# A change to a kernel

A Trainium2 kernel in raw Bass. Each change is traced through the code before it is run; then its result is given, and at the end why.

## The inputs

The reference program's inputs, by name, type and shape:

~~~text
x: float32 [1250, 512]
src: int32 [41250]
dst: int32 [41250]
edge_attr_8: float32 [41250, 8]
L0_gnn_ln_g: float32 [512]
L0_gnn_ln_b: float32 [512]
L0_gnn_Wq: float32 [512, 512]
L0_gnn_bq: float32 [512]
L0_gnn_Wk: float32 [512, 512]
L0_gnn_bk: float32 [512]
L0_gnn_Wv: float32 [512, 512]
L0_gnn_bv: float32 [512]
L0_gnn_W1: float32 [512, 512]
L0_gnn_b1: float32 [512]
L0_gnn_W2: float32 [512, 512]
L0_gnn_b2: float32 [512]
L0_mix_Wq: float32 [512, 512]
L0_mix_bq: float32 [512]
L0_mix_Wk: float32 [512, 512]
L0_mix_bk: float32 [512]
L0_mix_Wv: float32 [512, 512]
L0_mix_bv: float32 [512]
L0_mix_Wp: float32 [512, 512]
L0_mix_bp: float32 [512]
~~~

## The kernel

This version passes the check below. Parts that the changes do not touch are left out, as marked.

~~~python
import concourse.bass as bass
from concourse import mybir
from contextlib import ExitStack
F32 = mybir.dt.float32
BF16 = mybir.dt.bfloat16
I32 = mybir.dt.int32
U32 = mybir.dt.uint32
ALU = mybir.AluOpType
ACT = mybir.ActivationFunctionType
AX = mybir.AxisListType
N, D, H = 1250, 512, 8
HD = D // H
E = 41250
P = 125
NT = N // P
T = E // P
KC = D // 128
# ... lines 18 to 20 left out
ROW = 2 + H
G = 3
SG = 15
NG = T // G
NS = T // SG
# ... lines 26 to 28 left out
HV = HD + 1
BIG = 3.0e38
# ... lines 31 to 37 left out
class Count:
    def __init__(self, eng, sem):
        self.eng, self.sem, self.n, self.adds = eng, sem, 0, 0
    def inc(self, instruction):
        instruction.then_inc(self.sem, 1)
        self.n = self.n + 1
        self.adds += 1
    def link(self, instruction):
        self.inc(instruction)
        self.eng.wait_ge(self.sem, self.n)
# ... lines 48 to 69 left out
def past(s, n):
    return s >= n if isinstance(s, int) else True
def gps_layer(nc, x, src, dst, w_edge, ln_g, ln_b, Wq, bq, Wk, bk, Wv, bv, W1, b1, W2, b2,
              mWq, mbq, mWk, mbk, mWv, mbv, mWp, mbp, out, dbg=None):
    ctx = ExitStack()
    with ctx:
        ctx.enter_context(nc.allow_non_contiguous_dma(reason="columns of biases; rows of edges"))
        def sb(name, shape, dt=F32):
            return ctx.enter_context(nc.sbuf_tensor(name, shape, dt))
        def sem(name):
            return ctx.enter_context(nc.semaphore(name))
        def dram(name, shape):
            return nc.dram_tensor(name, shape, F32).ap()
        sorted_rows = dram("sorted_rows", [E, ROW])
        score_tab = dram("score_tab", [N * N, H])
        prob_tab = dram("prob_tab", [N * N, H])
        sorted_probs = dram("sorted_probs", [E, H + 1])
        XN = sb("XN", [P, NT, D])
        V1 = sb("V1", [P, NT, H, HV])
        W = [sb(f"W{i}", [128, KC, D]) for i in range(3)]
        KQ = sb("KQ", [128, 10000])
        XR = sb("XR", [128, 15600])
        ident = sb("ident", [128, 128])
# ... lines 93 to 98 left out
        bias_row = [sb(f"bias_row{i}", [P, D]) for i in range(3)]
        cols = sb("cols", [128, 6, KC])
        qbias = sb("qbias", [128, KC])
        minus1 = sb("minus1", [128, 1])
        eps_c = sb("eps_c", [128, 1])
# ... lines 104 to 109 stand in the diff
        relu_out = sb("relu_out", [P, 2 * G, 128], BF16)
        rank = [sb(f"rank{i}", [P, G]) for i in range(2)]
# ... lines 112 to 115 left out
        mv = sb("mv", [P, 2])
        rstd = sb("rstd", [P, 2])
        ta = [sb(f"ta{i}", [P, D]) for i in range(2)]
        tb = [sb(f"tb{i}", [128, KC, 128]) for i in range(2)]
        tc = sb("tc", [P, D])
        payr = [sb(f"payr{i}", [P, SG, ROW]) for i in range(2)]
# ... lines 122 to 127 stand in the diff
        QT = KQ[:, 5000:10000].rearrange("p (k n) -> p k n", k=KC)
        QM = KT
        hist = XR[0:CAT, 0:HI * T].rearrange("p (h t) -> p h t", h=HI)
        hist_flat = XR[0:LO, 0:HI * T]
        cum = XR[0:LO, 3640:3640 + HI * T + 1]
        baseA = XR[0:CAT, 8192:8192 + HI * T // 2].bitcast(BF16).rearrange("p (h t) -> p h t", h=HI)
        baseB = XR[0:CAT, 10010:10010 + HI * T // 2].bitcast(BF16).rearrange("p (h t) -> p h t", h=HI)
        qz = [XR[:, 11832 + 1000 * i:12832 + 1000 * i].rearrange("p (k b n) -> p k b n", k=KC, b=2) for i in range(2)]
        stage = [XR[0:P, 4096 * i:4096 * i + 4096] for i in range(2)]
        rows = XR[0:P, 0:T * ROW].rearrange("p (t c) -> p t c", c=ROW)
        Z0 = T * ROW
        zc = [XR[0:P, Z0 + 2640 * i:Z0 + 2640 * (i + 1)] for i in range(4)]
        score = zc[0].rearrange("p (t h) -> p t h", h=H)
        F0 = Z0 + 2640 * 4
        entry = XR[0:P, Z0 + 2640 * 2:Z0 + 2640 * 2 + T * (H + 1)].rearrange("p (t c) -> p t c", c=H + 1)
        flag = [XR[0:P, F0 + T * i:F0 + T * (i + 1)] for i in range(5)]
        halo = sb("halo", [P, 2, 2])
# ... lines 145 to 148 left out
        carry_in = sb("carry_in", [P, 4, H])
        cT = sb("cT", [H, 3, 128])
        PT = [KQ[0:P, 0:10000].rearrange("p (t o h) -> p t o h", t=NT, h=H),
              XR[0:P, 0:10000].rearrange("p (t o h) -> p t o h", t=NT, h=H)]
        def kq(i, shape):
            a = KQ[0:shape[0], 5000 + 520 * i:5000 + 520 * i + 512]
            return a
        km = KQ[0:P, 5000:5512]
        mt = KQ[0:P, 5520:6032]
        me = KQ[0:P, 6040:6552]
        vm = KQ[0:P, 6560:7080].rearrange("p (h c) -> p h c", h=H)
# ... lines 160 to 165 stand in the diff
            "edges_loaded", "weights_loaded", "x_loaded", "biases_loaded", "mix_weights_loaded",
            "proj_loaded", "w12_loaded", "mix_biases_loaded"))
# ... lines 168 to 185 left out
        s_bse = sem("base_gathered")
# ... lines 187 to 190 left out
        s_qk = sem("qkv_ready")
        s_qe = sem("q_evacuated")
        s_ve = sem("kv_evacuated")
# ... lines 194 to 197 left out
        s_st = [sem(f"score_stored{i}") for i in range(2)]
# ... lines 199 to 204 left out
        s_drain = [sem(f"drained{i}") for i in range(2)]
        s_soft = sem("probs_ready")
# ... lines 207 to 209 left out
        s_thr = sem("thresholds_ready")
        s_feedC = [sem(f"feedC{i}") for i in range(2)]
# ... lines 212 to 217 stand in the diff
        s_mexp = sem("mix_exp_ready")
        s_mk = sem("mix_kv_ready")
# ... lines 220 to 248 left out
        wv = lambda a: a.rearrange("(k p) n -> p k n", p=128)
        colv = lambda a: a.rearrange("(k p) -> p k", p=128)
        @block.sync
        def _(sp):
            for i, a in enumerate((src, dst)):
                sp.dma_start(XR[0:110, 4000 + 375 * i:4375 + 375 * i].bitcast(I32).rearrange("p (b q) -> p b q", b=3),
                             a.rearrange("(b r q) -> r b q", r=110, q=P)).then_inc(s_ldE, 16)
# ... lines 256 to 263 stand in the diff
                if past(g, 2):
                    sp.wait_ge(s_Adone[half], (g + (-half)) * (8 * SG))
                sp.dma_start(payr[half][:, :, 2:ROW], w_tiles[:, bass.ds(g * SG, SG), :]).then_inc(s_feed[half], 16)
                sp.wait_ge(s_pos, (g + 1) * (SG // G))
                sp.dma_start(payr[half][:, :, 0:2], od[:, bass.ds(g * SG, SG), :]).then_inc(s_feed[half], 16)
                sp.dma_start(idxr[half][:, :], pos[:, bass.ds(g * SG, SG)]).then_inc(s_feed[half], 16)
            steps(sp, NS, 2)(feed_a)
            for half in range(2):
                sp.wait_ge(s_Adone[half], 16 * SG * (NS // 2))
                sp.wait_ge(s_st[half], 16 * 15)
            sp.dma_start(rows, sorted_rows.rearrange("(p t) c -> p t c", t=T)).then_inc(s_rows, 16)
            sr = sorted_rows.rearrange("(p t) c -> p t c", t=T)
            sp.dma_start(halo[1:P, 0, :], sr[0:P - 1, T - 1, 0:2]).then_inc(s_rows, 16)
            sp.dma_start(halo[0:P - 1, 1, :], sr[1:P, 0, 0:2]).then_inc(s_rows, 16)
            sp.wait_ge(s_idxB, 1)
            idxB = flag[4].bitcast(U32)
            def drain(half, g):
                sp.dma_start(score[:, bass.ds(g * SG, SG), :],
                             payr[half][:, :, :].rearrange("p t c -> p (t c)")[:, 0:SG * H].rearrange("p (t h) -> p t h", h=H)).then_inc(s_drain[half], 16)
            def feed_b(g, half):
                if past(g, 2):
                    sp.wait_ge(s_Bdone[half], (g + (-half)) * (8 * SG))
                    drain(half, g + (-2))
                sp.dma_start(idxr[half][:, :], idxB[:, bass.ds(g * SG, SG)]).then_inc(s_feedB[half], 16)
            steps(sp, NS, 2)(feed_b)
            for half in range(2):
                sp.wait_ge(s_Bdone[half], 16 * SG * (NS // 2))
                drain(half, NS - 2 + half)
            sp.wait_ge(s_soft, 1)
            sp.dma_start(sorted_probs.rearrange("(p t) c -> p t c", t=T), entry).then_inc(s_ent, 16)
            sp.wait_ge(s_ent, 16)
            p_tiles = sorted_probs.rearrange("(t q) c -> q t c", q=P)
            def feed_c(g, half):
                if past(g, 2):
                    sp.wait_ge(s_Cdone[half], (g + (-half)) * (8 * SG))
                sp.dma_start(payr[half][:, :, 0:H + 1], p_tiles[:, bass.ds(g * SG, SG), :]).then_inc(s_feedC[half], 16)
            steps(sp, NS, 2)(feed_c)
            for half in range(2):
                sp.wait_ge(s_Cdone[half], 16 * SG * (NS // 2))
            sp.wait_ge(s_out, 16 * NT)
            sp.wait_ge(s_zero, 16 * ZD)
        @block.gpsimd
        def _(pool):
            pool.memset(ident[:, :], 0.0).then_inc(s_const, 1)
# ... lines 308 to 313 left out
            pool.memset(V1[:, :, :, HD:HV], 1.0).then_inc(s_const, 1)
            pool.memset(halo[:, :, :], -1.0).then_inc(s_const, 1)
# ... lines 316 to 335 left out
            def scatter_rows(g, half, done):
                for k in range(SG):
                    pool.indirect_dma_start(out=sorted_rows, out_offset=bass.IndirectOffsetOnAxis(ap=idxr[half][:, k:k + 1], axis=0),
                                            in_=payr[half][:, k, :], in_offset=None).then_inc(done, 16)
            stream(s_feed, 48, s_Adone, scatter_rows)
            for half in range(2):
                pool.wait_ge(s_st[half], 16 * 15)
            def gather_scores(g, half, done):
                wait_apart(s_drain[half], (g + (-half)) * 8 if past(g, 2) else None)
                ring = payr[half][:, :, :].rearrange("p t c -> p (t c)")
                for k in range(SG):
                    pool.indirect_dma_start(out=ring[:, k * H:(k + 1) * H], out_offset=None, in_=score_tab,
                                            in_offset=bass.IndirectOffsetOnAxis(ap=idxr[half][:, k:k + 1], axis=0)).then_inc(done, 16)
            stream(s_feedB, 16, s_Bdone, gather_scores)
            pool.wait_ge(s_zero, 16 * ZD)
            def insert_probs(g, half, done):
                for k in range(SG):
                    pool.indirect_dma_start(out=prob_tab, out_offset=bass.IndirectOffsetOnAxis(ap=payr[half][:, k, H:H + 1].bitcast(U32), axis=0),
                                            in_=payr[half][:, k, 0:H], in_offset=None,
                                            bounds_check=N * N - 1, oob_is_err=False).then_inc(done, 16)
            stream(s_feedC, 16, s_Cdone, insert_probs)
        @block.scalar
        def _(act):
            ch = Count(act, s_a)
            zt = prob_tab.rearrange("(p z) h -> p (z h)", p=P)
            def clear_table(i):
                act.dma_start(zt[:, bass.ds(i * (ZR * ZC), ZR * ZC)].rearrange("p (r z) -> p r z", z=ZC),
                              zero[:, :].unsqueeze(1).to_broadcast([P, ZR, ZC])).then_inc(s_zero, 16)
            def hist_evac(g, u):
                act.wait_ge(s_catH, g + 1)
                act.activation(hist[0:LO, :, bass.ds(g * G, G)].rearrange("p h t -> p t h"),
                               bank[u][0:LO, 0:G * HI].rearrange("p (t h) -> p t h", t=G), ACT.Copy).then_inc(s_hist, 1)
            steps(act, NG, 4, head=6)(hist_evac)
            act.wait_ge(s_const, 10)
            def ranks(g, half):
                act.wait_ge(s_eq, g + 1)
                if past(g, 2):
                    act.wait_ge(s_pos, g + (-1))
                for k in range(G):
                    act.activation(relu_out[:, half * G + k, 0:P], bank[2 + half][0:P, k * 128:k * 128 + P], ACT.Relu,
# ... lines 376 to 382 stand in the diff
                act.activation(rstd[:, r:r + 1], mv[:, 1:2], ACT.Sqrt, bias=eps_c[0:P, :]).then_inc(s_sq, 1)
            def qkv(t, half):
                more = not (isinstance(t, int) and t == NT - 1)
# ... lines 386 to 392 stand in the diff
                if more:
                    root(t + 1, 0)
# ... lines 395 to 401 stand in the diff
                for i in range(1, R1):
                    ranks(*g(i))
# ... lines 404 to 410 stand in the diff
            def scores(t, half):
                for c, (d0, dn) in enumerate(DC):
# ... lines 413 to 415 left out
                    if past(t, 1) or c == 2:
                        act.wait_ge(s_st[ring], (t + (-half)) * 24 + 16 * ((half * 3 + c) // 2))
# ... lines 418 to 422 left out
                            ranks(t * R2 + (R0 + NT * R1 + i), i % 2)
                    act.wait_ge(s_sa, s * 4 + 4)
# ... lines 425 to 430 stand in the diff
                act.wait_ge(s_xsT, t + 1)
# ... lines 432 to 437 stand in the diff
                act.activation(me, me, ACT.Exp).then_inc(s_mexp, 1)
# ... lines 439 to 447 stand in the diff
                    act.wait_ge(s_my, t)
                act.activation(tb[0][:, :, 0:P], bank[4][:, :].rearrange("p (k n) -> p k n", k=KC)[:, :, 0:P], ACT.Copy).then_inc(s_moe, 1)
            steps(act, NT, 2)(mix2)
            act.wait_ge(s_mye, NT)
            act.dma_start(bias_row[0][:, :], b2.partition_broadcast(P)).then_inc(s_ldb2, 16)
            act.wait_ge(s_zm, 1)
            act.activation(zc[2], zc[2], ACT.Exp).then_inc(s_ex, 1)
            pt = prob_tab.rearrange("(t p o) h -> p t (o h)", p=P, o=N)
            act.wait_ge(s_thr, 1)
            act.wait_ge(s_ent, 16)
            def load_probs(c, half):
                counts = [act.value_load(thr[0:1, bass.ds(c, 1), k:k + 1].rearrange("p a b -> p (a b)"), min_val=1, max_val=8 * SG * NS)
                          for k in range(2)]
                for k in range(2):
                    act.wait_ge(s_Cdone[k], counts[k])
                if past(c, 2):
                    act.wait_ge(s_pv, c + (-1))
                act.dma_start(PT[half].rearrange("p t o h -> p t (o h)"), pt[:, :, bass.ds(c * (P * H), P * H)]).then_inc(s_ptl[half], 16)
            def store(c):
# ... lines 467 to 473 stand in the diff
                act.dma_start(tc[:, :], x[bass.ds(c * P, P), :]).then_inc(s_xrl, 16)
                act.wait_ge(s_vT, c + 1)
                act.activation(tb[0][:, :, 0:P], bank[2][:, :].rearrange("p (k n) -> p k n", k=KC)[:, :, 0:P], ACT.Copy).then_inc(s_vTe, 1)
                act.wait_ge(s_y1, c + 1)
                for m in range(KC):
                    act.activation(tb[1][:, m, 0:P], bank[3][:, m * 128:m * 128 + P], ACT.Identity,
# ... lines 480 to 485 stand in the diff
        @block.tensor
        def _(pe):
            mm = nc.tensor.matmul
            pe.wait_ge(s_const, 13)
            pe.wait_ge(s_cast, 1)
            for a in range(2):
                for b in range(3):
                    last = nc.tensor.transpose(bank[a][0:P, b * 128:b * 128 + 110],
                                               KQ[0:110, 375 * (3 * 0 + a) + b * P:375 * a + (b + 1) * P], ident[0:110, 0:110])
            last.then_inc(s_edT, 1)
            def histogram(g, u):
                pe.wait_ge(s_cat, g + 1)
                if past(g, 4):
                    pe.wait_ge(s_hist, g + (-3))
                for k in range(G):
                    last = mm(bank[u][0:LO, k * HI:(k + 1) * HI], cat[u][:, k, 0:LO], cat[u][:, k, LO:CAT], start=True, stop=True)
                last.then_inc(s_catH, 1)
            steps(pe, NG, 4, head=6)(histogram)
            pe.wait_ge(s_tot, 1)
            mm(bank[6][0:LO, 0:HI], tri[:, :], small[:, 0, :], start=True, stop=False)
            mm(bank[6][0:LO, 0:HI], ones[:, :], small[:, 1, :], start=False, stop=True).then_inc(s_start, 1)
            pe.wait_ge(s_base, 1)
            def transpose_cat(g, u):
                tr = bank[u % 2][0:CAT, 0:G * 64].bitcast(BF16).rearrange("p (k n) -> p k n", k=G)
                pe.wait_ge(s_cat, NG + g + 1)
                if past(g, 2):
# ... lines 512 to 515 left out
            def ranking(g, u):
                half = u % 2
                pe.wait_ge(s_catT, g + 1)
                if past(g, 2):
                    pe.wait_ge(s_rank, g * 3 + (-3))
                    pe.wait_ge(s_pos, g + (-1))
                for k in range(G):
                    eq = bank[2 + half][0:P, k * 128:k * 128 + P]
                    mm(eq, catT[half][:, k, 0:P], catT[half][:, k, 0:P], start=True, stop=False)
                    last = mm(eq, identb[0:P, 0:P], negtri[:, 0:P], start=False, stop=True)
                last.then_inc(s_eq, 1)
                for k in range(G):
                    b = bank[half][0:P, 256 + k * HI:256 + (k + 1) * HI]
                    mm(b, catT[half][:, k, 0:P], baseA[:, :, bass.ds(g * G + k, 1)], start=True, stop=False)
                    last = mm(b, catT[half][:, k, 0:P], baseB[:, :, bass.ds(g * G + k, 1)], start=False, stop=True)
                last.then_inc(s_bse, 1)
                if not isinstance(g, int) or g + 1 < NG:
                    transpose_cat(g + 1, (u + 1) % 4)
# ... lines 534 to 540 stand in the diff
                pe.wait_ge(s_xh, t + 1)
                if past(t, 1):
                    pe.wait_ge(s_x2, t * 4)
                for k in range(KC):
                    last = nc.tensor.transpose(bank[4][:, k * 128:k * 128 + P], ta[half][:, k * 128:(k + 1) * 128], ident[0:P, 0:P])
                last.then_inc(s_xhT, 1)
                rank_next(0)
# ... lines 548 to 567 stand in the diff
                    s = t * 3 + c
                    for h in range(H):
                        if past(t, 1) or c > 0 or h >= 4:
                            pe.wait_ge((s_sa, s_sd)[h % 2], s * 4 + (h // 2 - 1))
                        mm(bank[4 + h % 4][0:P, 0:dn], qz[half][:, h // 2, h % 2, :], KT[:, h // 2, d0:d0 + dn],
                           start=True, stop=True).then_inc(s_sc, 1)
                        if h % 4 == 3:
                            i = 2 * c + h // 4
                            ranking(t * R2 + (R0 + NT * R1 + i), (R0 + NT * R1 + R2 * half + i) % 4)
# ... lines 577 to 582 stand in the diff
            def mix1(t, half):
                pe.wait_ge(s_xs, t + 1)
                if past(t, 1):
                    pe.wait_ge(s_xnT, t)
# ... lines 587 to 592 stand in the diff
                for m in range(KC):
                    for k in range(KC):
                        last = mm(bank[1][:, m * 128:m * 128 + P], W[0][:, k, m * 128:(m + 1) * 128], tb[half][:, k, 0:P],
                                  start=(k == 0), stop=(k == KC - 1))
                last.then_inc(s_mp, 1)
                for j in range(1, 3):
# ... lines 599 to 604 stand in the diff
                for k in range(KC):
                    last = mm(bank[4 + k // 2][:, (k % 2) * 2 * HV:(k % 2 + 1) * 2 * HV], km[:, k * 128:(k + 1) * 128],
# ... lines 607 to 610 left out
            pe.wait_ge(s_ldwp, 16)
            def mix2(t, half):
                pe.wait_ge(s_qms, t + 1)
                if past(t, 1):
                    pe.wait_ge(s_mon, t)
                for k in range(KC):
                    last = mm(bank[2 + k // 2][0:P, (k % 2) * 2 * HV:(k % 2 + 1) * 2 * HV], qt[:, k, 0:P], kv[:, k, :, :], start=True, stop=True)
                last.then_inc(s_mo, 1)
                pe.wait_ge(s_mon, t + 1)
                if past(t, 1):
                    pe.wait_ge(s_moe, t)
                for k in range(KC):
                    last = nc.tensor.transpose(bank[4][:, k * 128:k * 128 + P], ta[0][:, k * 128:(k + 1) * 128], ident[0:P, 0:P])
                last.then_inc(s_moT, 1)
                pe.wait_ge(s_moe, t + 1)
                if past(t, 1):
                    pe.wait_ge(s_mye, t)
                for k in range(KC):
                    last = mm(bank[5][0:P, :], tb[0][:, k, 0:P], W[2][:, k, :], start=(k == 0), stop=(k == KC - 1))
# ... lines 630 to 632 left out
            for r in range(3):
                pe.wait_ge(s_cin, r + 1)
                nc.tensor.transpose(bank[6][0:H, 0:P], carry_in[:, 0, :], ident[0:P, 0:P])
                nc.tensor.transpose(bank[6][0:H, 128:128 + P], carry_in[:, 1, :], ident[0:P, 0:P]).then_inc(s_cT, 1)
                pe.wait_ge(s_co, r + 1)
                nc.tensor.transpose(bank[7][0:P, 0:H], cT[:, 2, 0:P], ident[0:H, 0:H]).then_inc(s_cb, 1)
# ... lines 639 to 670 left out
        def _(dve):
# ... lines 672 to 690 left out
            def build_cat(g, half):
# ... lines 692 to 695 left out
                v.tensor_tensor(cat[half][:, :, LO:CAT], hi_b.to_broadcast([P, G, HI]),
                                iota[:, 0:HI].unsqueeze(1).to_broadcast([P, G, HI]), ALU.is_equal).then_inc(s_cat, 1)
# ... lines 698 to 702 left out
            dve.wait_ge(s_hist, NG)
# ... lines 704 to 708 left out
            v.tensor_tensor(small[:, 0, :], cum1[:, :, T - 1], small[:, 1, :], ALU.subtract).then_inc(s_tot, 1)
# ... lines 710 to 714 left out
            v.tensor_tensor(baseB[0:LO, :, :], hist[0:LO, :, :], baseA[0:LO, :, :], ALU.subtract).then_inc(s_base, 1)
            def evacuate_catT(g, u):
                dve.wait_ge(s_trp, g + 1)
                if past(g, 2):
                    dve.wait_ge(s_bse, g + (-1))
                tr = bank[u % 2][0:CAT, 0:G * 64].bitcast(BF16).rearrange("p (k n) -> p k n", k=G)
                v.tensor_copy(catT[u % 2][:, :, 0:P], tr[:, :, 0:P]).then_inc(s_catT, 1)
            def position(g, u):
                dve.wait_ge(s_bse, g + 1)
                ch.link(v.tensor_tensor(sel[:, :, :], bank[u % 2][0:P, 256:256 + G * HI].rearrange("p (k h) -> p k h", k=G),
                                        cat[u][:, :, LO:CAT], ALU.mult))
                ch.link(v.tensor_reduce(sel1[:, :], sel[:, :, :], AX.X, ALU.add))
                dve.wait_ge(s_rank, g * 3 + 3)
                v.tensor_tensor(pos[:, bass.ds(g * G, G)], sel1[:, :], rank[u % 2][:, :], ALU.add).then_inc(s_pos, 1)
            def positions(g, u, between=None):
                known = isinstance(g, int)
                if past(g, 1):
                    position(g + (-1), (u - 1) % 4)
                    dve.wait_ge(s_pos, g)
                if not known or g + 2 < NG:
# ... lines 735 to 737 left out
                if not known or g + 1 < NG:
# ... lines 739 to 744 left out
            def wait_apart(semaphore, value):
                dve.wait_ge(semaphore, value)
                ch.inc(v.memset(idle[0:1, 1:2], 0.0))
            def normalize(dst_ap, src_ap, var_n):
                wait_apart(s_d, ch.n)
                ch.inc(v.bn_stats(stat[:, :], src_ap))
                wait_apart(s_d, ch.n)
                v.bn_aggr(mv[:, :], stat[:, :]).then_inc(s_var, 1)
                return var_n
            def finish_norm(dst_ap, src_ap, r, sq_n):
                dve.wait_ge(s_sq, sq_n)
# ... lines 756 to 762 stand in the diff
            def norm_again(t):
                ch.link(finish_norm(tile(t), tile(t), 0, t * 2 + 1))
                normalize(None, tile(t), None)
            def norm_done(t, half):
# ... lines 767 to 772 stand in the diff
                def second():
                    if more:
                        norm_again(t + 1)
                def third():
# ... lines 777 to 783 stand in the diff
                    norm_first(t + 1)
                positions(*g(0))
# ... lines 786 to 794 stand in the diff
            steps(dve, NT, 2, tail=2, chains=(ch,))(qkv)
            dve.wait_ge(s_qe, 4 * NT)
            def stage_q(t, half):
                if past(t, 2):
                    dve.wait_ge(s_sc, t * 24 + (-24))
                v.tensor_copy(qz[half][0:64, :, 0, :], QT[0:64, :, bass.ds(t * P, P)])
                v.tensor_copy(qz[half][64:128, :, 1, :], QT[64:128, :, bass.ds(t * P, P)]).then_inc(s_qs, 1)
            def scores(t, half):
                for c, (d0, dn) in enumerate(DC):
# ... lines 804 to 806 left out
                    if past(t, 1) or c == 2:
                        dve.wait_ge(s_st[ring], (t + (-half)) * 24 + 16 * ((half * 3 + c) // 2))
# ... lines 809 to 815 left out
                    if c == 1 and not (isinstance(t, int) and t == NT - 1):
# ... lines 817 to 819 left out
            position(NG - 1, (NG - 1) % 4)
            idxB = flag[4].bitcast(U32)
            dve.wait_ge(s_rows, 48)
            v.scalar_tensor_tensor(out=idxB, in0=rows[:, :, 0], scalar=float(N), in1=rows[:, :, 1], op0=ALU.mult, op1=ALU.add).then_inc(s_idxB, 1)
            for c in range(NT):
                ch.link(v.tensor_scalar(zc[1][:, 0:T], rows[:, :, 0], float((c + 1) * P), None, ALU.is_lt))
                ch.link(v.tensor_reduce(ends[:, 0, c:c + 1], zc[1][:, 0:T], AX.X, ALU.add))
            v.memset(idle[0:1, 1:2], 0.0).then_inc(s_cnt, 1)
            dve.wait_ge(s_end, 1)
            e0, e1, e2 = ends[0:1, 1, :], ends[0:1, 2, :], ends[0:1, 3, :]
            ch.link(v.tensor_scalar(e0, bank[6][0:1, 0:NT], float((P * SG - 1) // 2), 1.0 / (P * SG), ALU.add, ALU.mult))
            ch.link(v.tensor_scalar(e0, e0, RNE, None, ALU.add))
            ch.link(v.tensor_scalar(e0, e0, RNE, None, ALU.subtract))
            ch.link(v.tensor_scalar(e1, e0, 0.5, -0.25, ALU.mult, ALU.add))
            ch.link(v.tensor_scalar(e1, e1, RNE, None, ALU.add))
            ch.link(v.tensor_scalar(e1, e1, RNE, None, ALU.subtract))
            ch.link(v.tensor_tensor(e2, e0, e1, ALU.subtract))
            ch.link(v.tensor_scalar(thr[:, :, 0], e2, 16.0 * SG, 1.0, ALU.mult, ALU.max))
            v.tensor_scalar(thr[:, :, 1], e1, 16.0 * SG, 1.0, ALU.mult, ALU.max).then_inc(s_thr, 1)
            dve.wait_ge(s_ldbm, 48)
            ch.link(v.memset(kv[:, :, :, :], 0.0))
            ch.link(v.memset(vm[:, :, HD:HV], 1.0))
# ... lines 842 to 848 stand in the diff
                for m in range(KC):
                    last = v.tensor_scalar(qe[:, m, 0:P], bank[1][:, m * 128:m * 128 + P], cols[:, 4, m:m + 1], 0.0, ALU.add, ALU.min)
                last.then_inc(s_mmin, 1)
                for m in range(KC):
                    last = v.tensor_scalar(qt[:, m, 0:P], bank[1][:, m * 128:m * 128 + P], cols[:, 4, m:m + 1], 0.0, ALU.add, ALU.max)
                ch.link(last)
                dve.wait_ge(s_mexp, t * 2 + 1)
                ch.link(v.tensor_tensor(QM[:, :, bass.ds(t * P, P)], qt[:, :, 0:P], qe[:, :, 0:P], ALU.add))
                dve.wait_ge(s_mp, t * 3 + 2)
                ch.link(v.tensor_tensor(mt, bank[2][0:P, :], bias_row[0][:, :], ALU.add))
                v.tensor_scalar(me, mt, 0.0, None, ALU.min).then_inc(s_mmin, 1)
                dve.wait_ge(s_mp, t * 3 + 3)
                ch.link(v.tensor_tensor(vm[:, :, 0:HD], bank[3][0:P, :].rearrange("p (h c) -> p h c", h=H),
# ... lines 862 to 867 stand in the diff
                    for a in range(2):
                        block_ = kv[64 * a:64 * a + 64, 2 * b:2 * b + 2, a, :]
# ... lines 870 to 873 left out
            def mix2(t, half):
                if past(t, 1):
                    dve.wait_ge(s_mo, t)
                v.tensor_copy(qt[:, :, 0:P], QM[:, :, bass.ds(t * P, P)]).then_inc(s_qms, 1)
                dve.wait_ge(s_mo, t + 1)
                for b in range(2):
                    ch.link(v.reciprocal(mrec[:, 4 * b:4 * b + 4], bank[2 + b][0:P, 0:4 * HV].rearrange("p (h c) -> p h c", h=4)[:, :, HD]))
                if past(t, 1):
                    dve.wait_ge(s_moT, t)
                for b in range(2):
                    last = v.tensor_tensor(ta[0][:, 256 * b:256 * b + 256].rearrange("p (h c) -> p h c", h=4),
                                           bank[2 + b][0:P, 0:4 * HV].rearrange("p (h c) -> p h c", h=4)[:, :, 0:HD],
                                           mrec[:, 4 * b:4 * b + 4].unsqueeze(2).to_broadcast([P, 4, HD]), ALU.mult)
                last.then_inc(s_mon, 1)
                xt = XN[:, bass.ds(t, 1), :].rearrange("p a d -> p (a d)")
                ch.link(v.tensor_tensor(xt, xt, bias_row[2][:, :], ALU.add))
# ... lines 890 to 904 stand in the diff
            ch.link(v.tensor_tensor(same_next[:, T - 1:T], oo[:, T - 1:T], halo[:, 1, 0:1], ALU.is_equal))
            ch.link(v.tensor_scalar(cut, same_prev, -1.0, BIG, ALU.add, ALU.mult))
# ... lines 907 to 912 stand in the diff
                dve.wait_ge(s_cT, r + 1)
                ch.link(v.tensor_copy(cT[:, 0, 0:P], bank[6][0:H, 0:P]))
                ch.link(v.tensor_copy(cT[:, 1, 0:P], bank[6][0:H, 128:128 + P]))
                ch.link(v.memset(cT[:, 2, :], first))
                if reverse:
                    ch.link(v.tensor_tensor_scan(cT[:, 2, 0:P - 1][:, ::-1], cT[:, 1, 1:P][:, ::-1], cT[:, 0, 1:P][:, ::-1], first, op0, op1))
                else:
                    ch.link(v.tensor_tensor_scan(cT[:, 2, 1:P], cT[:, 1, 0:P - 1], cT[:, 0, 0:P - 1], first, op0, op1))
# ... lines 921 to 932 stand in the diff
            ch.link(v.tensor_scalar(cut, same_next, -1.0, -1.0, ALU.add, ALU.mult))
            ch.link(v.tensor_tensor(fh, fh, cut.unsqueeze(1).to_broadcast([P, H, T]), ALU.mult))
            def back_scan(initial):
                for h in range(H):
# ... lines 937 to 944 stand in the diff
            ph = zc[2].rearrange("p (h t) -> p h t", h=H)
            sh = zc[1].rearrange("p (h t) -> p h t", h=H)
            def sum_scan(initial):
                for h in range(H):
# ... lines 949 to 963 stand in the diff
                dve.wait_ge(s_pv, c + 1)
                vb = lambda b: bank[b][0:P, 0:4 * HV].rearrange("p (h c) -> p h c", h=4)
                for b in range(2):
                    ch.link(v.tensor_scalar(den[:, 4 * b:4 * b + 4], vb(b)[:, :, HD], 1e-16, None, ALU.add))
                ch.link(v.reciprocal(den[:, :], den[:, :]))
                if past(c, 1):
                    dve.wait_ge(s_vT, c)
                for b in range(2):
                    last = v.tensor_tensor(ta[0][:, 256 * b:256 * b + 256].rearrange("p (h c) -> p h c", h=4), vb(b)[:, :, 0:HD],
                                           den[:, 4 * b:4 * b + 4].unsqueeze(2).to_broadcast([P, 4, HD]), ALU.mult)
                last.then_inc(s_vals, 1)
                xt = XN[:, bass.ds(c, 1), :].rearrange("p a d -> p (a d)")
                dve.wait_ge(s_xrl, c * 16 + 16)
                ch.link(v.tensor_tensor(xt, xt, tc[:, :], ALU.add))
                ch.link(v.tensor_tensor(xt, xt, bias_row[0][:, :], ALU.add))
# ... lines 979 to 981 left out
                if past(c, 1):
                    dve.wait_ge(s_out, c * 16)
                y = ta[1]
                ch.link(finish_norm(y[:, :], xt, 0, 2 * NT + 1 + c))
                ch.link(v.tensor_scalar(hot[:, :], y[:, 64:112], 0.5, None, ALU.is_gt))
                ch.link(v.tensor_tensor(hot[:, :], hot[:, :], down16[:, :], ALU.mult))
                ch.link(v.tensor_reduce(dig[:, 0:3], hot[:, :].rearrange("p (a b) -> p a b", b=16), AX.X, ALU.max))
                ch.link(v.tensor_scalar(dig[:, 3:6], dig[:, 0:3], 0.0, None, ALU.is_gt))
                ch.link(v.tensor_scalar(dig[:, 0:3], dig[:, 0:3], 16.0, -1.0, ALU.subtract, ALU.mult))
                ch.link(v.tensor_tensor(dig[:, 0:3], dig[:, 0:3], dig[:, 3:6], ALU.mult))
                ch.link(v.scalar_tensor_tensor(out=dig[:, 6:7], in0=dig[:, 1:2], scalar=16.0, in1=dig[:, 0:1], op0=ALU.mult, op1=ALU.add))
# ... lines 993 to 1044 left out
~~~

## The check

Each version is built for the chip and then run in the instruction-level simulator with its race detector on. The run must end, and the outputs must be finite and agree with the reference within bounds. A version can fail by a data race, a semaphore race, a deadlock, NaN or inf, wrong values, a read of memory that it has not written, or a refusal by the build. The simulator fills memory that was never written with NaN and refuses most reads of bytes that still belong to an earlier tile.

## Change 1, to the kernel above

~~~diff
--- before.py
+++ after.py
@@ -104,6 +104,7 @@
         od = sb("od", [P, T, 2])
         lo = sb("lo", [P, T])
         hi = sb("hi", [P, T])
+        lastp, place = lo[:, :], hi[:, :]
         pos = sb("pos", [P, T], U32)
         cat = [sb(f"cat{i}", [P, G, 128], BF16) for i in range(4)]
         catT = [sb(f"catT{i}", [CAT, G, 128], BF16) for i in range(2)]
@@ -122,6 +123,7 @@
         idxr = [sb(f"idxr{i}", [P, SG], U32) for i in range(2)]
         idle = sb("idle", [1, 2])
         zero = sb("zero", [P, ZC])
+        saved = sb("saved", [P, NT, 2])
         ends = sb("ends", [P, 4, NT])
         thr = sb("thr", [1, NT, 2], I32)
         KT = KQ[:, 0:5000].rearrange("p (k n) -> p k n", k=KC)
@@ -160,6 +162,9 @@
         qe = KQ[:, 7080:7592].rearrange("p (k n) -> p k n", k=KC)
         qt = KQ[:, 7600:8112].rearrange("p (k n) -> p k n", k=KC)
         kv = KQ[:, 8120:8120 + 8 * HV].rearrange("p (k b c) -> p k b c", k=KC, b=2)
+        xnv = KQ[:, 8660:9172].rearrange("p (k n) -> p k n", k=KC)
+        WV = XR[:, 5940:7988].rearrange("p (k n) -> p k n", k=KC)
+        bv_row = XR[0:P, 7988:8500]
         mrec = KQ[0:P, 8650:8658]
         bank = [ctx.enter_context(nc.psum_tensor(f"bank{i}", [128, 512], F32)) for i in range(8)]
         s_ldE, s_ldW, s_ldx, s_ldb, s_ldwm, s_ldwp, s_ldw12, s_ldbm = (sem(n) for n in (
@@ -212,6 +217,12 @@
         s_Cdone = [sem(f"inserted{i}") for i in range(2)]
         s_xs = sem("xn_staged")
         s_xsT = sem("xn_transposed")
+        s_xv = sem("normed_again")
+        s_xvT = sem("normed_again_transposed")
+        s_xvx = sem("v_input_ready")
+        s_v = sem("v_ready")
+        s_ve1 = sem("v_evacuated")
+        s_ldv = sem("v_weights_loaded")
         s_xnT = sem("xnT_ready")
         s_mp = sem("mix_projected")
         s_mmin = sem("mix_min_ready")
@@ -256,8 +267,7 @@
             sp.dma_start(XN[:, :, :], x.rearrange("(t p) d -> p t d", p=P)).then_inc(s_ldx, 16)
             for i, a in enumerate((ln_g, ln_b, bq, bk, mbq, b1)):
                 sp.dma_start(cols[:, i, :], colv(a)).then_inc(s_ldb, 16)
-            sp.dma_start(bias_row[0][:, :], bv.partition_broadcast(P)).then_inc(s_ldb, 16)
-            for i, a in enumerate((Wq, Wk, Wv)):
+            for i, a in enumerate((Wq, Wk)):
                 sp.dma_start(W[i][:, :, :], wv(a)).then_inc(s_ldW, 16)
             w_tiles = w_edge.rearrange("(t q) h -> q t h", q=P)
             def feed_a(g, half):
@@ -376,7 +386,7 @@
                                    bias=minus1[0:P, :], accum_out=rank[half][:, k:k + 1]).then_inc(s_rank, 1)
             for g in range(R0):
                 ranks(g, g % 2)
-            act.wait_ge(s_ldb, 16 * 7)
+            act.wait_ge(s_ldb, 16 * 6)
             ch.link(act.mul(qbias[:, :], cols[:, 2, :], SCALE))
             def root(t, r):
                 act.wait_ge(s_var, t * 2 + (r + 1))
@@ -386,7 +396,7 @@
                 g = lambda i: (t * R1 + (R0 + i), (R0 + i) % 2)
                 act.wait_ge(s_xhT, t + 1)
                 if past(t, 2):
-                    act.wait_ge(s_qk, t * 3 + (-3))
+                    act.wait_ge(s_qk, t * 2 + (-2))
                 for k in range(KC):
                     act.activation(tb[half][:, k, 0:P], bank[4][:, k * 128:k * 128 + P], ACT.Identity,
                                    bias=cols[:, 1, k:k + 1], scale=cols[:, 0, k:k + 1]).then_inc(s_x2, 1)
@@ -395,7 +405,7 @@
                 ranks(*g(0))
                 if more:
                     root(t + 1, 1)
-                act.wait_ge(s_qk, t * 3 + 1)
+                act.wait_ge(s_qk, t * 2 + 1)
                 for m in range(KC):
                     act.activation(QT[:, m, bass.ds(t * P, P)], bank[5][:, m * 128:m * 128 + P], ACT.Identity,
                                    bias=qbias[:, m:m + 1], scale=SCALE).then_inc(s_qe, 1)
@@ -404,7 +414,7 @@
             root(0, 0)
             root(0, 1)
             steps(act, NT, 2, tail=2, chains=(ch,))(qkv)
-            act.wait_ge(s_qk, 3 * NT)
+            act.wait_ge(s_qk, 2 * NT)
             for i, a in enumerate((mWq, mWk, mWv)):
                 act.dma_start(W[i][:, :, :], wv(a)).then_inc(s_ldwm, 16)
             st = score_tab.rearrange("(o d) h -> o (d h)", d=N)
@@ -425,6 +435,10 @@
                     act.wait_ge(s_sd, s * 4 + 4)
                     act.dma_start(st[bass.ds(t * P, P), d0 * H:(d0 + dn) * H], stage[ring][:, 0:dn * H]).then_inc(s_st[ring], 16)
             steps(act, NT, 2, tail=2)(scores)
+            for half in range(2):
+                act.wait_ge(s_st[half], 16 * 15)
+            act.dma_start(WV, wv(Wv)).then_inc(s_ldv, 16)
+            act.dma_start(bv_row, bv.partition_broadcast(P)).then_inc(s_ldv, 16)
             for i, a in enumerate((mbk, mbv, mbp)):
                 act.dma_start(bias_row[i][:, :], a.partition_broadcast(P)).then_inc(s_ldbm, 16)
             def mix1(t, half):
@@ -432,6 +446,12 @@
                 if past(t, 2):
                     act.wait_ge(s_mp, t * 3 + (-3))
                 act.activation(tb[half][:, :, 0:P], bank[0][:, :].rearrange("p (k n) -> p k n", k=KC)[:, :, 0:P], ACT.Copy).then_inc(s_xnT, 1)
+                act.wait_ge(s_xvT, t + 1)
+                if past(t, 1):
+                    act.wait_ge(s_v, t)
+                for k in range(KC):
+                    act.activation(xnv[:, k, 0:P], bank[6][:, k * 128:k * 128 + P], ACT.Identity,
+                                   bias=cols[:, 1, k:k + 1], scale=cols[:, 0, k:k + 1]).then_inc(s_xvx, 1)
                 act.wait_ge(s_mmin, t * 2 + 1)
                 act.activation(qe[:, :, 0:P], qe[:, :, 0:P], ACT.Exp).then_inc(s_mexp, 1)
                 act.wait_ge(s_mmin, t * 2 + 2)
@@ -439,9 +459,9 @@
                 clear_table(t)
             steps(act, NT, 2)(mix1)
             act.wait_ge(s_mp, 3 * NT)
+            act.dma_start(W[2][:, :, :], wv(mWp)).then_inc(s_ldwp, 16)
             for i, a in enumerate((W1, W2)):
                 act.dma_start(W[i][:, :, :], wv(a)).then_inc(s_ldw12, 16)
-            act.dma_start(W[2][:, :, :], wv(mWp)).then_inc(s_ldwp, 16)
             def mix2(t, half):
                 act.wait_ge(s_moT, t + 1)
                 if past(t, 1):
@@ -467,7 +487,7 @@
                 act.wait_ge(s_fin, c + 1)
                 act.dma_start(out[bass.ds(c * P, P), :], ta[1][:, :]).then_inc(s_out, 16)
             def tail(c, half):
-                if not (isinstance(c, int) and c == NT - 1):
+                if not (isinstance(c, int) and c >= NT - 2):
                     load_probs(c + 1, 1 - half)
                 if past(c, 1):
                     store(c + (-1))
@@ -480,6 +500,8 @@
                                    bias=cols[:, 5, m:m + 1]).then_inc(s_y1e, 1)
                 act.wait_ge(s_var, 2 * NT + 1 + c)
                 act.activation(rstd[:, 0:1], mv[:, 1:2], ACT.Sqrt, bias=eps_c[0:P, :]).then_inc(s_sq, 1)
+                if isinstance(c, int) and c == NT - 2:
+                    load_probs(NT - 1, 1 - half)
             load_probs(0, 0)
             steps(act, NT, 2, tail=2)(tail)
             store(NT - 1)
@@ -534,7 +556,7 @@
             transpose_cat(0, 0)
             for g in range(R0):
                 ranking(g, g % 4)
-            pe.wait_ge(s_ldW, 48)
+            pe.wait_ge(s_ldW, 32)
             def qkv(t, half):
                 def rank_next(i):
                     ranking(t * R1 + (R0 + i), (R0 + i) % 4)
@@ -548,20 +570,17 @@
                 pe.wait_ge(s_x2, t * 4 + 4)
                 for j in range(2):
                     if past(t, 1):
-                        pe.wait_ge((s_qe, s_ve)[j], t * (4, 5)[j])
+                        pe.wait_ge((s_qe, s_ve)[j], t * 4)
                     for m in range(KC):
                         for k in range(KC):
                             last = mm(bank[5 + j][:, m * 128:m * 128 + P], W[j][:, k, m * 128:(m + 1) * 128], tb[half][:, k, 0:P],
                                       start=(k == 0), stop=(k == KC - 1))
                     last.then_inc(s_qk, 1)
                     rank_next(1 + j)
-                for k in range(KC):
-                    last = mm(bank[7][0:P, :], tb[half][:, k, 0:P], W[2][:, k, :], start=(k == 0), stop=(k == KC - 1))
-                last.then_inc(s_qk, 1)
                 rank_next(3)
             steps(pe, NT, 2, tail=2)(qkv)
             pe.wait_ge(s_qe, 4 * NT)
-            pe.wait_ge(s_ve, 5 * NT)
+            pe.wait_ge(s_ve, 4 * NT)
             def scores(t, half):
                 pe.wait_ge(s_qs, t + 1)
                 for c, (d0, dn) in enumerate(DC):
@@ -577,6 +596,7 @@
             steps(pe, NT, 2, tail=2)(scores)
             pe.wait_ge(s_cnt, 1)
             mm(bank[6][0:1, 0:NT], V1[:, 0, 0, HD:HV], ends[:, 0, :], start=True, stop=True).then_inc(s_end, 1)
+            pe.wait_ge(s_thr, 1)
             pe.wait_ge(s_ldwm, 48)
             pe.wait_ge(s_sa, 4 * 3 * NT)
             pe.wait_ge(s_sd, 4 * 3 * NT)
@@ -587,6 +607,12 @@
                 for k in range(KC):
                     last = nc.tensor.transpose(bank[0][:, k * 128:k * 128 + P], ta[half][:, k * 128:(k + 1) * 128], ident[0:P, 0:P])
                 last.then_inc(s_xsT, 1)
+                pe.wait_ge(s_xv, t + 1)
+                if past(t, 1):
+                    pe.wait_ge(s_xvx, t * 4)
+                for k in range(KC):
+                    last = nc.tensor.transpose(bank[6][:, k * 128:k * 128 + P], tc[:, k * 128:(k + 1) * 128], ident[0:P, 0:P])
+                last.then_inc(s_xvT, 1)
                 pe.wait_ge(s_xnT, t + 1)
                 if past(t, 1):
                     pe.wait_ge(s_mk, t)
@@ -599,6 +625,14 @@
                     for k in range(KC):
                         last = mm(bank[1 + j][0:P, :], tb[half][:, k, 0:P], W[j][:, k, :], start=(k == 0), stop=(k == KC - 1))
                     last.then_inc(s_mp, 1)
+                pe.wait_ge(s_xvx, t * 4 + 4)
+                if past(t, 1):
+                    pe.wait_ge(s_ve1, t)
+                else:
+                    pe.wait_ge(s_ldv, 32)
+                for k in range(KC):
+                    last = mm(bank[7][0:P, :], xnv[:, k, 0:P], WV[:, k, :], start=(k == 0), stop=(k == KC - 1))
+                last.then_inc(s_v, 1)
                 pe.wait_ge(s_mk, t + 1)
                 if past(t, 1):
                     pe.wait_ge(s_kva, t)
@@ -756,7 +790,7 @@
                 ch.link(v.reciprocal(rstd[:, r:r + 1], rstd[:, r:r + 1]))
                 return v.tensor_scalar(dst_ap, src_ap, mv[:, 0:1], rstd[:, r:r + 1], ALU.subtract, ALU.mult)
             dve.wait_ge(s_ldx, 16)
-            dve.wait_ge(s_ldb, 16 * 7)
+            dve.wait_ge(s_ldb, 16 * 6)
             tile = lambda t: XN[:, bass.ds(t, 1), :].rearrange("p a d -> p (a d)")
             def norm_first(t):
                 normalize(None, tile(t), None)
@@ -767,6 +801,8 @@
                 if past(t, 2):
                     dve.wait_ge(s_xhT, t + (-1))
                 finish_norm(ta[half][:, :], tile(t), 1, t * 2 + 2).then_inc(s_xh, 1)
+                ch.inc(v.tensor_copy(saved[:, bass.ds(t, 1), 0], mv[:, 0:1]))
+                ch.inc(v.tensor_copy(saved[:, bass.ds(t, 1), 1], rstd[:, 1:2]))
             def qkv(t, half):
                 more = not (isinstance(t, int) and t == NT - 1)
                 g = lambda i: (t * R1 + (R0 + i), (R0 + i) % 4)
@@ -777,7 +813,7 @@
                     if more:
                         norm_done(t + 1, 1 - half)
                 def k_out():
-                    dve.wait_ge(s_qk, t * 3 + 2)
+                    dve.wait_ge(s_qk, t * 2 + 2)
                     for m in range(KC):
                         v.tensor_scalar(KT[:, m, bass.ds(t * P, P)], bank[6][:, m * 128:m * 128 + P], cols[:, 3, m:m + 1], None, ALU.add).then_inc(s_ve, 1)
                 if more:
@@ -786,9 +822,6 @@
                 positions(*g(1), second)
                 positions(*g(2), third)
                 positions(*g(3), k_out)
-                dve.wait_ge(s_qk, t * 3 + 3)
-                v.tensor_tensor(V1[:, bass.ds(t, 1), :, 0:HD].rearrange("p a h c -> p (a h) c"), bank[7][0:P, :].rearrange("p (h c) -> p h c", h=H),
-                                bias_row[0][:, :].rearrange("p (h c) -> p h c", h=H), ALU.add).then_inc(s_ve, 1)
             norm_first(0)
             norm_again(0)
             norm_done(0, 0)
@@ -842,7 +875,10 @@
             def mix1(t, half):
                 if past(t, 2):
                     dve.wait_ge(s_xsT, t + (-1))
-                v.tensor_copy(ta[half][:, :], XN[:, bass.ds(t, 1), :].rearrange("p a d -> p (a d)")).then_inc(s_xs, 1)
+                v.tensor_copy(ta[half][:, :], tile(t)).then_inc(s_xs, 1)
+                if past(t, 1):
+                    dve.wait_ge(s_xvT, t)
+                v.tensor_scalar(tc[:, :], tile(t), saved[:, bass.ds(t, 1), 0], saved[:, bass.ds(t, 1), 1], ALU.subtract, ALU.mult).then_inc(s_xv, 1)
                 dve.wait_ge(s_mp, t * 3 + 1)
                 if past(t, 1):
                     dve.wait_ge(s_kv, t)
@@ -862,6 +898,9 @@
                                         bias_row[1][:, :].rearrange("p (h c) -> p h c", h=H), ALU.add))
                 dve.wait_ge(s_mexp, t * 2 + 2)
                 v.scalar_tensor_tensor(out=km, in0=mt, scalar=0.0, in1=me, op0=ALU.max, op1=ALU.add).then_inc(s_mk, 1)
+                dve.wait_ge(s_v, t + 1)
+                v.tensor_tensor(V1[:, bass.ds(t, 1), :, 0:HD].rearrange("p a h c -> p (a h) c"), bank[7][0:P, :].rearrange("p (h c) -> p h c", h=H),
+                                bv_row.rearrange("p (h c) -> p h c", h=H), ALU.add).then_inc(s_ve1, 1)
                 dve.wait_ge(s_kv, t + 1)
                 for b in range(2):
                     got = bank[4 + b][:, 0:4 * HV].rearrange("p (k b c) -> p k b c", k=2, b=2)
@@ -890,15 +929,12 @@
                 dve.wait_ge(s_my, t + 1)
                 v.tensor_tensor(xt, bank[5][0:P, :], xt, ALU.add).then_inc(s_mye, 1)
             steps(dve, NT, 2, chains=(ch,))(mix2)
-            for half in range(2):
-                dve.wait_ge(s_drain[half], 16 * (NS // 2))
             z, f, p, s = zc[1], zc[2], zc[2], zc[3]
             zh = zc[1].rearrange("p (h t) -> p h t", h=H)
             fh = zc[2].rearrange("p (h t) -> p h t", h=H)
             mh = zc[3].rearrange("p (h t) -> p h t", h=H)
             same_prev, cut, same_next, pair_prev = flag[0], flag[1], flag[2], flag[3]
             oo, dd = rows[:, :, 0], rows[:, :, 1]
-            ch.link(v.tensor_tensor(zh.rearrange("p h t -> p t h"), score, rows[:, :, 2:ROW], ALU.mult))
             ch.link(v.tensor_tensor(same_prev[:, 1:T], oo[:, 1:T], oo[:, 0:T - 1], ALU.is_equal))
             ch.link(v.tensor_tensor(same_prev[:, 0:1], oo[:, 0:1], halo[:, 0, 0:1], ALU.is_equal))
             ch.link(v.tensor_tensor(same_next[:, 0:T - 1], oo[:, 0:T - 1], oo[:, 1:T], ALU.is_equal))
@@ -907,6 +943,14 @@
             ch.link(v.tensor_tensor(pair_prev[:, 1:T], dd[:, 1:T], dd[:, 0:T - 1], ALU.is_equal))
             ch.link(v.tensor_tensor(pair_prev[:, 0:1], dd[:, 0:1], halo[:, 0, 1:2], ALU.is_equal))
             ch.link(v.tensor_tensor(pair_prev, pair_prev, same_prev, ALU.mult))
+            ch.link(v.tensor_reduce(carry_in[:, 3, 0:1], cut, AX.X, ALU.min))
+            ch.link(v.tensor_reduce(carry_in[:, 3, 1:2], same_next, AX.X, ALU.min))
+            ch.link(v.tensor_reduce(carry_in[:, 3, 2:3], pair_prev, AX.X, ALU.min))
+            ch.link(v.tensor_tensor(lastp[:, 0:T - 1], dd[:, 0:T - 1], dd[:, 1:T], ALU.is_equal))
+            ch.link(v.tensor_tensor(lastp[:, T - 1:T], dd[:, T - 1:T], halo[:, 1, 1:2], ALU.is_equal))
+            ch.link(v.tensor_tensor(lastp, lastp, same_next, ALU.mult))
+            ch.link(v.scalar_tensor_tensor(out=place, in0=dd, scalar=float(N), in1=oo, op0=ALU.mult, op1=ALU.add))
+            ch.link(v.scalar_tensor_tensor(out=place, in0=lastp, scalar=float(4 * N * N), in1=place, op0=ALU.mult, op1=ALU.add))
             def carries(r, last_cols, through, op0, op1, first, reverse):
                 ch.link(v.tensor_copy(carry_in[:, 0, :], last_cols))
                 v.tensor_copy(carry_in[:, 1, :], through.to_broadcast([P, H])).then_inc(s_cin, 1)
@@ -921,12 +965,21 @@
                 v.memset(rstd[0:1, 0:1], 0.0).then_inc(s_co, 1)
                 dve.wait_ge(s_cb, r + 1)
                 ch.link(v.tensor_copy(carry_in[:, 2, :], bank[7][0:P, 0:H]))
+            TP = (NS - 2) * SG
+            for half in range(2):
+                dve.wait_ge(s_drain[half], 16 * (NS // 2 - 1))
+            for a, b in ((0, TP), (TP, T)):
+                if a:
+                    for half in range(2):
+                        dve.wait_ge(s_drain[half], 16 * (NS // 2))
+                ch.link(v.tensor_tensor(zh.rearrange("p h t -> p t h")[:, a:b, :], score[:, a:b, :], rows[:, a:b, 2:ROW], ALU.mult))
+                for h in range(H):
+                    last = v.tensor_tensor_scan(fh[:, h, a:b], cut[:, a:b], zh[:, h, a:b], fh[:, h, a - 1:a] if a else -BIG, ALU.add, ALU.max)
+                ch.link(last)
             def max_scan(initial):
                 for h in range(H):
                     last = v.tensor_tensor_scan(fh[:, h, :], cut, zh[:, h, :], initial(h), ALU.add, ALU.max)
                 ch.link(last)
-            max_scan(lambda h: -BIG)
-            ch.link(v.tensor_reduce(carry_in[:, 3, 0:1], cut, AX.X, ALU.min))
             carries(0, fh[:, :, T - 1], carry_in[:, 3, 0:1], ALU.add, ALU.max, -BIG, False)
             max_scan(lambda h: carry_in[:, 2, h:h + 1])
             sn_b = same_next.unsqueeze(1).to_broadcast([P, H, T])
@@ -937,8 +990,7 @@
                     last = v.tensor_tensor_scan(mh[:, h, ::-1], same_next[:, ::-1], fh[:, h, ::-1], initial(h), ALU.mult, ALU.add)
                 ch.link(last)
             back_scan(lambda h: 0.0)
-            ch.link(v.tensor_reduce(carry_in[:, 3, 0:1], same_next, AX.X, ALU.min))
-            carries(1, mh[:, :, 0], carry_in[:, 3, 0:1], ALU.mult, ALU.add, 0.0, True)
+            carries(1, mh[:, :, 0], carry_in[:, 3, 1:2], ALU.mult, ALU.add, 0.0, True)
             back_scan(lambda h: carry_in[:, 2, h:h + 1])
             v.tensor_tensor(zc[2], zc[1], zc[3], ALU.subtract).then_inc(s_zm, 1)
             dve.wait_ge(s_ex, 1)
@@ -949,15 +1001,10 @@
                     last = v.tensor_tensor_scan(sh[:, h, :], pair_prev, ph[:, h, :], initial(h), ALU.mult, ALU.add)
                 ch.link(last)
             sum_scan(lambda h: 0.0)
-            ch.link(v.tensor_reduce(carry_in[:, 3, 0:1], pair_prev, AX.X, ALU.min))
-            carries(2, sh[:, :, T - 1], carry_in[:, 3, 0:1], ALU.mult, ALU.add, 0.0, False)
+            carries(2, sh[:, :, T - 1], carry_in[:, 3, 2:3], ALU.mult, ALU.add, 0.0, False)
             sum_scan(lambda h: carry_in[:, 2, h:h + 1])
             ch.link(v.tensor_copy(entry[:, :, 0:H], sh.rearrange("p h t -> p t h")))
-            ch.link(v.tensor_tensor(cut[:, 0:T - 1], dd[:, 0:T - 1], dd[:, 1:T], ALU.is_equal))
-            ch.link(v.tensor_tensor(cut[:, T - 1:T], dd[:, T - 1:T], halo[:, 1, 1:2], ALU.is_equal))
-            ch.link(v.tensor_tensor(cut, cut, same_next, ALU.mult))
-            ch.link(v.scalar_tensor_tensor(out=flag[0], in0=dd, scalar=float(N), in1=oo, op0=ALU.mult, op1=ALU.add))
-            v.scalar_tensor_tensor(out=entry[:, :, H].bitcast(U32), in0=cut, scalar=float(4 * N * N), in1=flag[0], op0=ALU.mult, op1=ALU.add).then_inc(s_soft, 1)
+            v.tensor_copy(entry[:, :, H].bitcast(U32), place).then_inc(s_soft, 1)
             dve.wait_ge(s_soft, 1)
             dve.wait_ge(s_ldb2, 16)
             def tail(c, half):
~~~

### Trace

1. The hunks in order.
 - `lastp, place` alias `lo`, `hi`; `saved` is a new [P, NT, 2] buffer.
 - `xnv` = KQ 8660:9172, `WV` = XR 5940:7988, `bv_row` = XR 7988:8500; six new semaphores.
 - SP: the `bv` and `Wv` loads go. ACT/DVE wait on `s_ldb` for 96, PE on `s_ldW` for 32.
 - `s_qk` drops from 3 to 2 per tile, `s_ve` from 5 to 4; the V matmul on bank 7 and its DVE evacuation leave `qkv`.
 - ACT, after scores: waits on `s_st`, then loads `WV` and `bv_row` on `s_ldv`.
 - `mix1`: `tc` is normalized from `saved`, transposed in bank 6, evacuated to `xnv`, multiplied into bank 7, added into V1.
 - `mWp` load moves ahead of W1/W2; `load_probs(NT - 1)` moves later in `tail`; PE waits on `s_thr`.
 - Softmax: flag work is moved before the drain waits, the first max scan is split at TP, and carry columns 0, 1, 2 are reduced early.

2. Counts. Six `cols` loads give 6*16 = 96. Two weight loads give 32. The `j` loop raises `s_qk` twice per tile: t=0 gives 1, 2, t=5 gives 11, 12, t=9 gives 19, 20. ACT waits for `t * 2 + 1`, DVE for `t * 2 + 2`, and ACT at the end for 20. `k_out` raises `s_ve` by KC=4, and PE waits for `t * 4`, then 40. These agree.

3. `saved`. In `norm_done(t)`, `finish_norm` uses `mv[:, 0:1]` and `rstd[:, 1:2]`, and the reciprocal is linked. Could the next statistics overwrite `mv` before the copy reads it? Both copies use `ch.inc`, and `normalize` runs `wait_apart(s_d, ch.n)` before `bn_aggr`, so that value covers them. Both saved statistics describe the tile still in XN. `mix1` reads them long afterwards as [P, 1] scalars, before `mix2` adds into XN.

4. KQ space. `kv` is 8120:8640, `mrec` 8650:8658, `xnv` 8660:9172. The old QT data there was last read by `stage_q`, and the score matmuls follow that. No two of these views overlap.

5. XR space. T = 41250/125 = 330 and ROW = 10, so `rows` = 0:3300 and Z0 = 3300. Then `zc[0]` = 3300:5940, `zc[1]` = 5940:8580, `zc[2]` = 8580:11220, `zc[3]` = 11220:13860, and the flags follow to 15510. `WV` and `bv_row` therefore lie wholly in `zc[1]`. `stage[1]` = 4096:8192 also overlaps `WV`, and the two `act.wait_ge(s_st[half], 16 * 15)` cover all 15 stores per ring (30 in all). The score drains end at 5940 and stay clear.

6. Who else touches `zc[1]` between scores and `mix1`? DVE, in an unchanged block: `ch.link(v.tensor_scalar(zc[1][:, 0:T], rows[:, :, 0], float((c + 1) * P), None, ALU.is_lt))`, then `tensor_reduce(ends[:, 0, c:c + 1], zc[1][:, 0:T], ...)`, for c = 0..9. That writes and reads XR[0:125, 5940:6270]. The new load `act.dma_start(WV, wv(Wv))` writes XR[0:128, 5940:7988]. The shared bytes are columns 5940..6269, the first 330 fp32 of `WV[:, 0, :]`.

7. Does a wait put the DVE block before the load? ACT's printed path is `steps(act, NT, 2, tail=2)(scores)`, the two `s_st` waits, then the DMA. It has no wait on `s_cnt`, `s_thr` or `s_end`. DVE's block starts after `dve.wait_ge(s_rows, 48)`; SP issues those row loads only after its own `s_Adone` and `s_st` waits, so `s_st` completion precedes the block rather than following it. The block cannot be finished when ACT passes `s_st`.

8. Does a wait put the load before the DVE block? DVE waits on `s_rows`, then `s_end`, then `s_ldbm` 48. None is raised by the `WV` load, whose semaphore is `s_ldv`. The only printed wait on it is PE's `pe.wait_ge(s_ldv, 32)` at t=0 of `mix1`. PE's `pe.wait_ge(s_thr, 1)` orders PE behind the DVE block but does nothing for a DMA that ACT has already queued. Neither order is established, so write-write and read-write pairs stand open on these bytes. Besides the race, the 0/1 mask may replace Wv columns, or Wv values may enter the counts.

9. `bv_row` reaches column 8500, and `baseA` starts at 8192. The last `ranking` in scores is issued after the last score matmul and reads `baseA` after raising `s_eq`. `s_st` covers the evacuated scores, not those later matmuls; ACT shows no wait on `s_bse` or `s_pos` at this point. For t = 327..329, h=0, the bf16 offset is about f32 column 8355, inside `bv_row`. This is a second, narrower unordered pair.

10. Banks 6 and 7. The bank 6 transposes wait on `s_thr`, which follows the linked DVE read of `bank[6][0:1, 0:NT]`. Reuse waits on `s_xvx` 4t, and bank 7 on `s_ve1`. `tc` is rewritten after `s_xvT` t; `xnv` after `s_v` t. `bv_row` is read after `s_v`, which PE raised after `s_ldv` 32. Each reuse has its wait.

11. The partial drain wait: NS = 22, so 16*(11-1) = 160 out of 176. Could the 11th drain's increments help meet 160? The 11th is issued after the full `s_Bdone`, which needs the last gather, and that gather waited for `s_drain` (22-2)*8 = 160. The tenth has landed by then. TP = 20*15 = 300, and the last two drains write tiles 300..329, outside the first pass.

12. The rest. `lo`/`hi` hold edge digits, needed only for building `cat`. Carry columns 0..2 of `carry_in[:, 3]` are distinct and `carries` writes rows 0..2. W[2] is reloaded after `s_mp` 30. `load_probs(9)` waits on `s_pv` 8 and precedes no PE work that it depends on. No deadlock appears.

13. Weighing. The certain fault is the unordered overlap between the `WV` load and DVE's counting scratch in `zc[1][:, 0:T]`; `bv_row` against `baseA` is possible as well. Wrong values would only be a consequence. The forecast is that the race detector stops the run over XR columns 5940..6269, or slightly earlier over `baseA`.

Verdict before the run: it fails with a data race (chance of passing: 4 in 100).

### Result

The version failed with a data race.

~~~text
RaceCondition: Single-core race (core 0)
WRITE(XR) without proper synchronization with prior op READ(XR) which is PE instruction #2583, but this WRITE is only synchronized with PE instructions through #2582. The current op is SDMA packets on HWDGE queue of Activation (qActDynamicHW) engines 0,1,2,3,4 (#34 on engine 0).
Prior Instruction I-5350 :  PE Matmult out=[dt.float32@bank1_set+256:[[512, 125], [1, 11]]] in=[dt.bfloat16@XR_set+16711:[[31200, 125], [330, 11]], dt.bfloat16@catT1_set:[[384, 125], [1, 125]]] start_tensor_calc=True stop_tensor_calc=False tile_size=(128, 128) tile_position=(0, 0) 
Current Instruction I-1934 : ACT DMACopy out=[dt.float32@XR_set+7988:[[15600, 125], [1, 512]]] in=[dt.float32@in_L0_gnn_bv_dram_set:[[0, 125], [1, 512]]] queue=qActDynamicHW mode=Copy oob_is_err=True cce_op=AluOpType.bypass single_packet=False ant_dge_precooked=True  update:S[v_weights_loaded]+=16
~~~

## Trying a fix

Step 9 found this fault: the write is `bv_row` at XR+7988, and PE #2583 reads `baseA` at bf16 16711, t=327. Steps 6 to 8 leave `WV` open against the DVE counts. One ACT wait on `s_cnt` must order both loads behind both readers.

~~~diff
--- before.py
+++ after.py
@@ -438,4 +438,5 @@
             for half in range(2):
                 act.wait_ge(s_st[half], 16 * 15)
+            act.wait_ge(s_cnt, 1)
             act.dma_start(WV, wv(Wv)).then_inc(s_ldv, 16)
             act.dma_start(bv_row, bv.partition_broadcast(P)).then_inc(s_ldv, 16)
~~~

DVE raises `s_cnt` after `position(NG - 1)` has waited for `s_bse` at NG and after the last linked reduction of `zc[1]`. The wait therefore covers the `baseA` reads and the counting scratch. The risk is a cycle, but `s_cnt` needs only the row loads, which need scatters and score stores that ACT has already issued. The `ldbm` loads are awaited only after `s_thr`. A second hidden fault in the softmax or tail remains the main doubt. Chance of passing: 86 in 100.

The patched version passed the check.

The pass bears out that no race or deadlock remains in the simulator; the patched version was not run on a chip. The patch cures both overlaps, though `WV`'s was never reported. "needs only the row loads" is false: `position(NG - 1, ...)` also waits on `s_bse` and `s_rank`. A wait on `s_thr` would also do.

## Why change 1 failed

The deciding rule, from the code and message: an overwrite that another engine than the reader's issues needs a wait that covers the last reader. ACT's `act.wait_ge(s_eq, g + 1)` for the last group reaches only the matmul before the reported read. `s_cnt` carries it through DVE's wait on `s_bse`, and the Trainium skill's tensor engine page has matmuls complete in program order.

Earlier, `bv` went to `bias_row[0]`, and DVE alone wrote `zc[1]`, after that wait.

A chip has no guarantee either. Harm is unclear: PE has no wait between the two matmuls, so the read probably ends first (not run).

The trace in hindsight. Step 9 named the reported pair; step 13 wrongly put it second.

Step 13, "`bv_row` against `baseA` is possible as well": no wait orders that pair either, and it is the one reported.

Step 7, "The block cannot be finished when ACT passes `s_st`": SP waits on the same semaphores, but ACT may pass its own wait late, so the block may or may not be finished by then.

Step 12's claim about `lo`/`hi` rests on left-out lines. The patched version raises no complaint against steps 10 and 11 in the simulator.

To carry over. When a DMA gets a new destination in a reused region, list every older view sharing its columns and check that the issuing queue waits on the own increment of the last reader or writer there, or on one ordered after it. An increment raised earlier in the same function, as `s_eq` is here, does not cover the matmuls after it.
